# A change to a kernel

A Trainium2 kernel in raw Bass. Each change is traced through the code before it is run; then its result is given, and at the end why.

## The inputs

From the reference program:

~~~python
kernel_name = 'mk_seq_preln_d2_jaxref_r8_e9e58f'
~~~

The reference program's inputs, by name, type and shape:

~~~text
L0_attn_x: float32 [16, 256, 128]
L0_attn_Wq: float32 [128, 128]
L0_attn_bq: float32 [128]
L0_attn_Wk: float32 [128, 128]
L0_attn_bk: float32 [128]
L0_attn_Wv: float32 [128, 128]
L0_attn_bv: float32 [128]
L0_attn_Wg: float32 [128, 128]
L0_attn_bg: float32 [128]
L0_attn_Wo: float32 [128, 128]
L0_attn_bo: float32 [128]
L0_attn_gamma: float32 [128]
L0_attn_beta: float32 [128]
L0_ffn_gate_w: float32 [128, 64]
L0_ffn_gate_b: float32 [64]
L0_ffn_w1: float32 [64, 128, 512]
L0_ffn_b1: float32 [64, 512]
L0_ffn_w2: float32 [64, 512, 128]
L0_ffn_b2: float32 [64, 128]
L1_attn_W_kv_down: float32 [128, 128]
L1_attn_W_k_up: float32 [128, 128]
L1_attn_W_v_up: float32 [128, 128]
L1_attn_W_q: float32 [128, 128]
L1_attn_W_q_rope: float32 [128, 32]
L1_attn_W_k_rope: float32 [128, 32]
L1_attn_W_o: float32 [128, 128]
L1_ffn_Wr: float32 [8, 128]
L1_ffn_W1: float32 [8, 512, 128]
L1_ffn_W2: float32 [8, 128, 256]
~~~

## The kernel

This version passes the check below. Parts that the changes do not touch are left out, as marked.

~~~python
from contextlib import ExitStack
import numpy as np
import concourse.bass as bass
from concourse import mybir
ALU = mybir.AluOpType
ACT = mybir.ActivationFunctionType
AX = mybir.AxisListType
F32 = mybir.dt.float32
BF16 = mybir.dt.bfloat16
U32 = mybir.dt.uint32
U8 = mybir.dt.uint8
F16 = mybir.dt.float16
P = 128
B, T = 16, 256
NTOK = B * T
NT = NTOK // P
GT = 4
GN = GT * P
NG = NT // GT
# ... lines 20 to 25 left out
HB = P // 2
NB3 = 2 * P + 64
NCONST = 4
E0, K0, CAP, H0 = 64, 3, 64, 512
# ... lines 30 to 32 left out
NPAIR = E0 // 2
NH, HD, DR = 16, 8, 32
SCORE_SCALE = float(1.0 / np.sqrt(HD + DR))
ND = NH // 2
# ... lines 37 to 40 left out
KS = KM + 2
MASKED = -1e30
E1, K1, F1 = 8, 2, 256
REG = NTOK
ND1 = NTOK * K1 // P + E1
# ... lines 46 to 51 stand in the diff
UNITS = 2 * GB
F32R = mybir.dt.float32r
NROUND = E0 // RING
PX = P + 2
NPLACE = NTOK * K1
PAIRS = RING // 2
NQ = 4
class Chain:
    def __init__(self, eng, sem, group, n, base=0, first=0):
        self.eng, self.sem, self.base, self.n, self.k = eng, sem, group * n + base, n, first
    def __call__(self, ins):
        self.k += 1
        ins.then_inc(self.sem, 1)
        self.eng.wait_ge(self.sem, self.base + self.k)
    def end(self, last=None):
        last = self.n if last is None else last
        assert self.k == last, (self.k, last)
def after(g, n):
    return not isinstance(g, int) or g >= n
def within(g, n):
    return not isinstance(g, int) or g < n
class Group:
# ... lines 74 to 80 stand in the diff
            if there(k):
                stage(Group(j, p, k))
    full = lags // 2 + ahead
    for s in range(2 * full):
        step(s // 2, s % 2, lambda k: 0 <= s - k)
# ... lines 86 to 93 stand in the diff
    return g * (ND // 2) + (i - 3) // 2
def build(nc, x, first_w, first_b, w1, b1t, w2, b2, second_w, W1t, W2t, out, const, masks, rope):
    with ExitStack() as ctx:
        def sb(name, shape, dt=F32):
            return ctx.enter_context(nc.sbuf_tensor("sb_" + name, shape, dt))
# ... lines 99 to 103 left out
        rows1_in = nc.dram_tensor("rows1_in", [E1 * REG, PX], F32).ap()
        rows1_out = nc.dram_tensor("rows1_out", [NPLACE, P], F32).ap()
        pairbank = [ctx.enter_context(nc.psum_tensor(f"banks{i}", [P, 1024], F32)) for i in range(2)]
        bank = [pairbank[i // 2][:, i % 2 * 512:(i % 2 + 1) * 512] for i in range(4)]
        bank += [ctx.enter_context(nc.psum_tensor(f"bank{i}", [P, 512], F32)) for i in range(4, 8)]
        X = sb("X", [P, NT, P])
        cst = sb("cst", [P, 2 * P + E0 + ND1 + 3 * NT])
        iota_t = cst[:, 2 * P + E0:2 * P + E0 + ND1]
        iota128 = cst[:, 2 * P + E0 + ND1:2 * P + E0 + ND1 + NT]
        places, ids = (cst[:, 2 * P + E0 + ND1 + (1 + i) * NT:2 * P + E0 + ND1 + (2 + i) * NT] for i in range(2))
        ident = cst[:, 0:128]
# ... lines 115 to 117 left out
        ones = sb("ones", [P, P], BF16)
# ... lines 119 to 198 left out
        ones8 = sb("ones8", [P, E1])
# ... lines 200 to 202 left out
        gsum = sb("gsum", [P, NT])
# ... lines 204 to 223 left out
        xg = sb("xg", [P, 2, GT, PX])
# ... lines 225 to 231 left out
        ohp1 = sb("ohp1", [P, GT, K1, E1])
        M1 = sb("M1", [P, E1, GT + 1])
        M1b = sb("M1b", [P, E1, GT], BF16)
        before1 = sb("before1", [P, E1, GT + 1], BF16)
        within1 = sb("within1", [P, E1, GT + 1])
# ... lines 237 to 248 stand in the diff
        gw1 = sb("gw1", [P, NT, K1])
        xd = sb("xd", [P, NQ1, PX])
        dest = sb("dest", [P, LAP1], U32)
        xdT = sb("xdT", [P, 2, P])
        sg = sb("sg", [P, 2, F1])
        ac = sb("ac", [P, 2, F1])
        acT = sb("acT", [P, 2, F1])
        yd = sb("yd", [P, NQ1, P])
# ... lines 257 to 272 left out
        s_put = [sem("s_put0"), sem("s_put1")]
# ... lines 274 to 276 left out
        s_xs = [sem(f"s_xs{i}") for i in range(NQ)]
        s_xsTp, s_xsT, s_h, s_hs, s_hTp, s_hT, s_gT, s_yp, s_ys = (
            sem(n) for n in ("s_xsTp", "s_xsT", "s_h", "s_hs", "s_hTp", "s_hT", "s_gT", "s_yp", "s_ys"))
        s_yo = [sem(f"s_yo{i}") for i in range(NQ)]
        s_out = sem("s_out")
        s_w2c, s_pre = sem("s_w2c"), sem("s_pre")
        s_gexp, s_gsub = sem("s_gexp"), sem("s_gsub")
        s_gat = [sem("s_gat0"), sem("s_gat1")]
# ... lines 285 to 287 left out
        (s_xa, s_xaTp, s_xaT, s_foldp, s_fold, s_q1p, s_qh, s_ql, s_ropep, s_rt, s_kp, s_kh, s_kl, s_v1p, s_v1, s_rot, s_rh, s_rl,
         s_parts, s_max, s_maxr, s_ms, s_mTp, s_mT, s_st, s_exp, s_pv, s_raw, s_rawTp, s_norm,
         s_attTp, s_attT, s_wo1, s_x3, s_xg, s_xgTp, s_xgT, s_lg1, s_M1, s_pos1, s_row1) = (
            sem(n) for n in ("s_xa s_xaTp s_xaT s_foldp s_fold s_q1p s_qh s_ql s_ropep s_rt s_kp s_kh s_kl s_v1p s_v1 s_rot s_rh s_rl "
                             "s_parts s_max s_maxr s_ms s_mTp s_mT s_st s_exp s_pv s_raw s_rawTp s_norm "
                             "s_attTp s_attT s_wo1 s_x3 s_xg s_xgTp s_xgT s_lg1 s_M1 s_pos1 s_row1").split())
        s_fill, fill_from = [[sem(f"s_fill{i}") for i in range(RD)], s_yo], [0, 16 * (NPAIR // NQ)]
        s_shift = [sem(f"s_shift{i}") for i in range(RD)]
        s_scat1 = [sem("s_scat1_0"), sem("s_scat1_1")]
        s_put = s_put + s_scat1
        s_tok, tok_end = s_gat + s_put[:2], 16 * (NPAIR // NQ)
        put_from = [tok_end] * 2 + [16 * GT * K1 * (NG // 2)] * 2
        c_C, c_R, c_Q = c_W, c_F, c_H
        from_C, from_R, from_Q = 6 * NG, 2 * NG, 12 * NG
        c_T = sem("c_T")
        s_fin1, s_fin = s_name, s_oh
        s_tot, s_tiles = sem("s_tot"), sem("s_tiles")
        s_xmore, s_place, s_dest = (sem(n) for n in ("s_xmore", "s_place", "s_dest"))
        s_sg, s_ac, s_acTp = s_q, s_k, s_g
        s_acT, s_ydp, s_yd = (sem(n) for n in "s_acT s_ydp s_yd".split())
        s_choice, choice_from = s_w, 32 * NROUND
        s_scaled, ended = s_cross, NG
        s_zero1 = sem("s_zero1")
# ... lines 311 to 315 left out
        def stands_alone(eng):
            eng.sem_inc(s_step, 1)
# ... lines 318 to 320 left out
        def _(sp):
            sp.dma_start(X[:, 0:GT, :], x[0:GN, :].rearrange("(t p) d -> p t d", p=P)).then_inc(s_x, 16)
# ... lines 323 to 326 left out
            sp.dma_start(X[:, GT:NT, :], x[GN:NTOK, :].rearrange("(t p) d -> p t d", p=P)).then_inc(s_xmore, 16)
# ... lines 328 to 331 left out
            def weights(pair, i):
                e = pair * 2
                sp.dma_start(w1r[:, 2 * i:2 * i + 2, :], w1[bass.ds(e, 2)].rearrange("e d h -> d e h")).then_inc(s_w[i], 16)
                sp.dma_start(w2r[:, 2 * i:2 * i + 2].rearrange("p e c d -> p (e c) d"),
                             w2[bass.ds(e, 2)].rearrange("e (c p) d -> p (e c) d", p=P)).then_inc(s_w[i], 16)
            def store(pair, q):
                sp.wait_ge(s_ys, pair + 1)
                sp.dma_start(slots_out[bass.ds(pair * P, P), :], ys[:, q, :]).then_inc(s_yo[q], 16)
# ... lines 340 to 343 left out
            for a in range(8):
                sp.dma_start(z1[4 * a:4 * a + 4].rearrange("a p n -> p a n"), zrow[:].unsqueeze(1).broadcast_to([P, 4, 8 * PX])).then_inc(s_zero1, 16)
# ... lines 346 to 355 left out
            for q in range(NQ):
                sp.wait_ge(s_yo[q], 16 * (NPAIR // NQ))
# ... lines 358 to 368 left out
            def fill(grp, i, h):
# ... lines 370 to 373 left out
                if after(g, 1) or i >= RD:
                    sp.wait_ge(s_st, 4 * (g * ND + i - RD) + 2 + 2 * h)
# ... lines 376 to 379 left out
                if h == 0 and isinstance(g, int) and g == 1 and i == 4:
                    sp.dma_start(w1d[:], W1t.rearrange("p (e n) -> p e n", e=E1)).then_inc(s_w2c, 16)
# ... lines 382 to 385 left out
                return lambda grp: stage(grp, k, *args), lag
            slots_of = []
            for i in range(ND):
                slots_of += [on(i, 3, fill, 1), on(i, 4, fill, 0)]
# ... lines 390 to 399 stand in the diff
            def tile_after(t, q):
                sp.wait_ge(s_xsTp, NPAIR + t - NQ1 + 1)
                stands_alone(sp)
# ... lines 403 to 417 stand in the diff
                sp.wait_ge(s_put[q], put_from[q] + 16 * (ND1 // NQ1))
            for g in range(NG):
                sp.dma_start(choice[g].rearrange("p (t k) d -> p t (k d)", k=K1), rows_t[:, g * GT:(g + 1) * GT, :]
                             ).then_inc(s_choice[g], 16)
            for g in range(NG):
                sp.wait_ge(s_fin, ended + g + 1)
                sp.dma_start(out_t[:, g * GT:(g + 1) * GT, :], X[:, g * GT:(g + 1) * GT, :]).then_inc(s_out, 16)
            sp.wait_ge(s_out, 16 * NG)
        @block.gpsimd
        def _(pool):
# ... lines 428 to 431 left out
            def scale_shift(i, grp):
                g = grp.g
                mine = slice(None), bass.ds(g * GT, GT)
# ... lines 435 to 438 left out
                pool.tensor_tensor(shift, nm[:, i, :], scale, ALU.mult).then_inc(s_rs[i], 1)
            def beta(grp):
# ... lines 441 to 444 left out
                pool.tensor_tensor(xt, xt, beta_b.unsqueeze(1).broadcast_to([P, GT, P]), ALU.add).then_inc(s_beta, 1)
# ... lines 446 to 448 left out
            for p in range(2):
                pool.wait_ge(s_xfst[p], 16 * (NG // 2))
            for pair in range(NPAIR):
                q = pair % NQ
                if pair >= NQ:
                    pool.wait_ge(s_xsTp, pair - NQ + 1)
                pool.indirect_dma_start(
                    out=xs[:, q, :], out_offset=None, in_=xf_rows[:, :],
                    in_offset=bass.IndirectOffsetOnAxis(ap=sid[:, pair:pair + 1], axis=0),
                    bounds_check=NTOK - 1, oob_is_err=False).then_inc(s_tok[q], 16)
            for q in range(NQ):
                pool.wait_ge(s_yo[q], 16 * (NPAIR // NQ))
            def is_first(g):
                return isinstance(g, int) and g == 0
            def gather0(grp):
# ... lines 464 to 467 left out
                pool.tensor_copy(gidx[:, grp.par, :, 0:K0], gslot[:, bass.ds(grp.g * GT, GT), :]).then_inc(s_gidx, 1)
                pool.wait_ge(s_gidx, grp.g + 1)
                stands_alone(pool)
                for t in range(GT):
                    for k in range(K0):
                        pool.indirect_dma_start(
                            out=R[:, grp.par, t * K0 + k, :], out_offset=None, in_=slots_out[:, :],
                            in_offset=bass.IndirectOffsetOnAxis(ap=gidx[:, grp.par, t, k:k + 1], axis=0),
                            bounds_check=NSLOT0 - 1, oob_is_err=False).then_inc(s_gat[t // 2 if is_first(grp.g) else grp.par], 16)
            def power3(grp):
                if not is_first(grp.g):
                    scale_shift(3, grp)
            def power4(grp):
                g, p = grp.g, grp.par
                power(4, grp)
# ... lines 483 to 488 stand in the diff
                pool.wait_ge(s_place, g + 1)
# ... lines 490 to 510 stand in the diff
            def norm_in(grp):
                act.wait_ge(s_xnTp, grp.g + 1)
                act.activation(xnT[:], bank[0][:], ACT.Copy).then_inc(s_xnT, 1)
            def queries_keys(grp):
                g, p = grp.g, grp.par
# ... lines 516 to 519 left out
            def gate(grp):
                act.wait_ge(s_g, grp.g + 1)
                act.activation(G[:, grp.par], bank[1][:], ACT.Sigmoid, bias=bg_c).then_inc(s_ge, 1)
            def cross(grp):
                act.wait_ge(s_cross, grp.g + 1)
                act.activation(AXT[:], bank[4][:, 0:GB * P].rearrange("p (b n) -> p b n", b=GB), ACT.Copy).then_inc(s_axt, 1)
            def assembled(grp):
# ... lines 527 to 530 left out
                act.activation(AD[:, grp.par], bank[2][:], ACT.Copy).then_inc(s_ad, 1)
            def attended(grp):
                act.wait_ge(s_av, grp.g + 1)
                act.activation(OT[:], bank[3][:], ACT.Copy).then_inc(s_ot, 1)
            def state_values(grp):
# ... lines 536 to 539 left out
                act.activation(V[:, grp.par].rearrange("p t d -> p (t d)"), bank[3][:], ACT.Copy).then_inc(s_ve_, 1)
            def router_in0(grp):
                act.wait_ge(s_xfTp, grp.g + 1)
                act.activation(xfT[:], bank[7][:], ACT.Copy).then_inc(s_xfT, 1)
            def logits0(grp):
                act.wait_ge(s_lg, grp.g + 1)
                act.activation(lg[:].rearrange("p t e -> p (t e)"), bank[7][:, 0:GT * E0], ACT.Copy).then_inc(s_lgc, 1)
# ... lines 547 to 614 left out
            def norm1_in(grp):
                act.wait_ge(s_xaTp, grp.g + 1)
                act.activation(xaT[:], bank[2][:], ACT.Copy).then_inc(s_xaT, 1)
# ... lines 618 to 628 left out
            def upper(grp, side):
# ... lines 630 to 632 left out
                act.activation(qkh[:, side], bank[2][:], ACT.Copy).then_inc((s_qh, s_kh)[side], 1)
            def values_in(grp):
                act.wait_ge(s_v1p, grp.g + 1)
                act.activation(V1[:, grp.par, :, :, 0:HD], bank[2][:].rearrange("p (t h d) -> p t h d", t=GT, h=NH), ACT.Copy).then_inc(s_v1, 1)
            def shift_rows(grp, i):
                g, r = grp.g, i % RD
                act.wait_ge(s_mTp, g * ND + i + 1)
                if after(g, 1) or i >= 2:
                    act.wait_ge(s_shift[(i - 2) % RD], 32 * g + (16 * (1 + (i - 2) // RD) if i >= 2 else 0))
                act.activation(mT[:, i % 2, :], bank[7][0:16, 0:P], ACT.Copy).then_inc(s_mT, 1)
                act.wait_ge(s_mT, g * ND + i + 1)
                act.dma_start(SQ[KM:KS, 2 * r:2 * r + 2, :].bitcast(F32), mT[:, i % 2, :]).then_inc(s_shift[r], 16)
            def exponentials(grp, i, n):
                act.wait_ge(s_st, (grp.g * ND + i) * 4 + n + 1)
                act.activation(PT[:, i % 2, n, :], bank[4 + n % 2][:, P:512], ACT.Exp, scale=SCORE_SCALE).then_inc(s_exp, 1)
            def raw_out(grp, i):
                act.wait_ge(s_pv, grp.g * (ND // 2) + i // 2 + 1)
                act.activation(raw[:], bank[6][:], ACT.Copy).then_inc(s_raw, 1)
            def attended_in(grp):
                act.wait_ge(s_attTp, grp.g + 1)
                act.activation(attT[:], bank[3][:], ACT.Copy).then_inc(s_attT, 1)
            def router_in(grp):
                act.wait_ge(s_xgTp, grp.g + 1)
                act.activation(xgT[:], bank[3][:], ACT.Copy).then_inc(s_xgT, 1)
# ... lines 657 to 662 left out
            own, late = NOW - 1, NOW + 1
            early_on = {1: [(lambda grp: upper(grp, 0), own)], 3: [(lambda grp: upper(grp, 1), own)], 4: [(values_in, own)]}
            late_on = {0: [(norm1_in, own)], 1: [(attended_in, late)], 3: [(rope_upper, own)], 5: [(router_in, late)], 7: [(combined_norm, 1)]}
            slots_of = []
            for i in range(ND):
                k, lag = next_duo(i, 2)
                slots_of += [some(i, 0)] + early_on.get(i, []) + [some(i, 1)]
# ... lines 670 to 689 stand in the diff
                    if q + AHEAD < left:
# ... lines 691 to 707 stand in the diff
                    last = act.activation(scaled[g][:, t, :], choice[g][:, t * K1 + 1, :], ACT.Copy, scale=gw1[:, g * GT + t, 1:2])
                last.then_inc(s_scaled, 1)
        @block.vector
        def _(dve):
            dve.memset(mhalf[:], -0.5)
# ... lines 713 to 732 left out
            def moments(i, link):
# ... lines 734 to 739 left out
                dve.tensor_scalar(ve[:, i, :], mv[:, i, :, 1], EPS, None, ALU.add).then_inc(s_ve[i], 1)
# ... lines 741 to 985 left out
            def combined_moments(grp):
                moments(3, combined_links(grp, 1))
            def rotate(grp):
# ... lines 989 to 991 left out
            def rope_lower(grp):
# ... lines 993 to 995 left out
            def lower(grp, side):
                dve.wait_ge((s_qh, s_kh)[side], grp.g + 1)
                dve.tensor_tensor(qkl[:, side], bank[2][:], qkh[:, side].bitcast(F32), ALU.subtract).then_inc((s_ql, s_kl)[side], 1)
            def maxima(grp, i, n):
# ... lines 1000 to 1004 left out
                if n == UNITS - 1:
                    dve.wait_ge(s_maxr, u * UNITS + UNITS)
                    mm = m.rearrange("p h b c -> p (h b) c")
                    upper, lower = (ms[:, i % 2, 8 * j:8 * j + 8].rearrange("p (a c) -> p a c", c=2) for j in range(2))
                    dve.tensor_tensor(mm[:, :, 1], mm[:, :, 1], mm[:, :, 2], ALU.max).then_inc(s_ms, 1)
                    dve.wait_ge(s_ms, 3 * u + 1)
                    dve.tensor_scalar(upper, mm[:, :, 0:2], -1.0, None, ALU.mult).then_inc(s_ms, 1)
                    dve.wait_ge(s_ms, 3 * u + 2)
                    dve.scalar_tensor_tensor(lower, mm[:, :, 0:2], -1.0, upper.bitcast(F32), ALU.mult, ALU.subtract).then_inc(s_ms, 1)
            def divide(grp, m):
                g = grp.g
                n = g * (ND // 2) + m
                dve.wait_ge(s_rawTp, n + 1)
                if m == 0 and after(g, 1):
                    dve.wait_ge(s_attTp, g)
                v4 = bank[7][:].rearrange("p (c j b d) -> p c j b d", c=2, j=4, b=GB)
                dve.reciprocal(rec[:].rearrange("p c j b -> p (c j b)"), bank[7][:].rearrange("p (a d) -> p a d", d=32)[:, :, HD]).then_inc(s_norm, 1)
                dve.wait_ge(s_norm, 2 * n + 1)
                for c in range(2):
                    last = dve.tensor_tensor(
                        att[:, c::2, 4 * m * HD:4 * (m + 1) * HD].rearrange("p b (j d) -> p j b d", j=4),
                        v4[:, c, :, :, 0:HD], rec[:, c].unsqueeze(3).broadcast_to([P, 4, GB, HD]), ALU.mult)
                last.then_inc(s_norm, 1)
            def output_sums(grp):
# ... lines 1029 to 1033 left out
                dve.sem_inc(s_x3, 1)
                sums(4, link, xt)
                link.end(2)
            def output_moments(grp):
# ... lines 1038 to 1040 left out
            def output_norm(grp):
                g, p = grp.g, grp.par
                if after(g, 2):
                    dve.wait_ge(s_scat1[p], 16 * GT * K1 * grp.half)
                normalize(4, grp, X[:, bass.ds(g * GT, GT), :], xg[:, p, :, 0:P]).then_inc(s_xg, 1)
            def choose1(grp):
# ... lines 1047 to 1059 left out
            def count1(grp):
# ... lines 1061 to 1066 left out
                                       ixg.rearrange("p t k -> p (t k)").unsqueeze(2).broadcast_to([P, GT * K1, E1]), ALU.is_equal))
                oh_e = oh1[:].rearrange("p t k e -> p k e t")
                dve.tensor_tensor(M1b[:], oh_e[:, 0], oh_e[:, 1], ALU.add)
                link(dve.tensor_tensor(M1[:, :, 1:GT + 1], oh_e[:, 0], oh_e[:, 1], ALU.add))
                link(dve.tensor_tensor_scan(before1[:].rearrange("p e t -> p (e t)"), within1[:].rearrange("p e t -> p (e t)"),
# ... lines 1072 to 1077 stand in the diff
                ixg, posg = ixa[:, bass.ds(g * GT, GT), :], posa[:, bass.ds(g * GT, GT), :]
                dve.wait_ge(s_pos1, g + 1)
                dve.tensor_copy(M1[:, :, 0], before1[:, :, GT])
                link(dve.tensor_tensor(ohp1[:], oh1[:], bank[3][:, 256:256 + GT * E1].rearrange("p (e t) -> p t e", t=GT).unsqueeze(2)
                                       .broadcast_to([P, GT, K1, E1]), ALU.mult))
                link(dve.tensor_reduce(posg, ohp1[:], AX.X, ALU.add))
                if after(g, 2):
                    dve.wait_ge(s_scat1[p], 16 * GT * K1 * grp.half)
# ... lines 1086 to 1091 stand in the diff
                return lambda grp: maxima(grp, k, n), lag
            def division(i):
                return lambda grp: divide(grp, (i - 3) // 2 % (ND // 2)), NOW if i >= 3 else late
            def choices(k):
                def stage(grp):
                    if isinstance(grp.g, int) and grp.g == 1:
                        if k == K0 - 1:
                            combine(grp, 0, K0)
# ... lines 1100 to 1107 stand in the diff
            for i in range(ND):
                slots_of.append(unit(i, 2, 1))
# ... lines 1110 to 1145 stand in the diff
            def d_dest(t, q, lap):
                dve.wait_ge(s_xs[q % NQ1], 16 * (lap * (LAP1 // NQ1) + q // NQ1 + 1))
                if q >= LAP1 or not isinstance(lap, int) or lap:
                    dve.wait_ge(s_yd, t - LAP1 + NQ1 + 1)
                dve.scalar_tensor_tensor(dest[:, q % LAP1:q % LAP1 + 1], xd[:, q % NQ1, P + 1:PX], tl[:, 0, bass.ds(t, 1)],
                                         xd[:, q % NQ1, P:P + 1], ALU.not_equal, ALU.add).then_inc(s_dest, 1)
            def lap_of(lap, left=ND1):
                for q in range(LAP1):
                    t = lap * LAP1 + q
                    d_turn(t, q % 2)
                    if q + AHEAD < left:
# ... lines 1157 to 1170 stand in the diff
                    last = dve.scalar_tensor_tensor(X[:, g * GT + t, :], choice[g][:, t * K1, :], gw1[:, g * GT + t, 0:1],
                                                    X[:, g * GT + t, :], ALU.mult, ALU.add)
                last.then_inc(s_fin1, 1)
                dve.wait_ge(s_fin1, ended + g + 1)
                dve.wait_ge(s_scaled, ended + g + 1)
                xt = X[:, g * GT:(g + 1) * GT, :]
                dve.tensor_tensor(xt, xt, scaled[g], ALU.add).then_inc(s_fin, 1)
        @block.tensor
        def _(pe):
# ... lines 1180 to 1200 left out
            def state_values(grp):
# ... lines 1202 to 1206 left out
                for t in range(GT):
                    last = pe.matmul(bank[3][:, t * P:(t + 1) * P], xnT[:, t * P:(t + 1) * P], wv_sb[:], start=False, stop=True,
                                     skip_group_check=True)
# ... lines 1210 to 1213 left out
            def level(grp, lo, hi):
                g, p = grp.g, grp.par
                for lv in range(lo, hi):
# ... lines 1217 to 1230 left out
                    else:
                        for t in range(GT):
                            for h in range(2):
                                mine = slice(t * P + h * HB, t * P + (h + 1) * HB)
# ... lines 1235 to 1264 left out
            def output(grp):
                pe.wait_ge(s_ot, grp.g + 1)
                bias(bank[4][:], bo_r, GT, P)
                for t in range(GT):
                    last = pe.matmul(bank[4][:, t * P:(t + 1) * P], OT[:, t * P:(t + 1) * P], wo_sb[:], start=False, stop=True,
                                     skip_group_check=True)
# ... lines 1271 to 1279 left out
            def logits0(grp):
                pe.wait_ge(s_xfT, grp.g + 1)
                bias(bank[7][:, 0:GT * E0], gb_r, GT, E0)
                for t in range(GT):
                    last = pe.matmul(bank[7][:, t * E0:(t + 1) * E0], xfT[:, t * P:(t + 1) * P], gw_sb[:], start=False, stop=True,
                                     skip_group_check=True)
# ... lines 1286 to 1340 left out
            def ahead(lap, i, n):
# ... lines 1342 to 1393 left out
            def max_scores(grp, i, n):
# ... lines 1395 to 1406 left out
                pe.matmul(bank[b][:, P:3 * P], identb[:], maskq[:].rearrange("p a b -> p (a b)"), start=False, stop=True,
                          skip_group_check=True).then_inc(s_max, 1)
# ... lines 1409 to 1432 left out
            def values(grp, i):
                g, p = grp.g, grp.par
                pe.wait_ge(s_exp, (g * ND + i + 1) * 4)
                if i == 0:
                    pe.wait_ge(s_v1, g + 1)
                if i % 2 == 0 and (i or after(g, 1)):
                    pe.wait_ge(s_raw, g * (ND // 2) + i // 2)
                c0 = (i % 2) * T
                for n in range(4):
                    h, b = n // 2, n % 2
                    pe.matmul(bank[6][32 * n:32 * n + 32, c0:c0 + T], V1[:, p, 2 * b, 2 * i + h, :], PT[:, i % 2, n, P:3 * P],
                              start=True, stop=False, tile_position=(0, 32 * n), skip_group_check=True)
                for n in range(4):
                    h, b = n // 2, n % 2
                    last = pe.matmul(bank[6][32 * n:32 * n + 32, c0 + P:c0 + T], V1[:, p, 2 * b + 1, 2 * i + h, :], PT[:, i % 2, n, 0:P],
                              start=False, stop=True, tile_position=(0, 32 * n), skip_group_check=True)
                if i % 2:
                    last.then_inc(s_pv, 1)
            def turn_values(grp, m):
                g = grp.g
                n = g * (ND // 2) + m
                pe.wait_ge(s_raw, n + 1)
                pe.wait_ge(s_mT, g * ND + (2 * m + 5 if m < 2 or within(g, NG - 1) else ND))
                if m or after(g, 1):
                    pe.wait_ge(s_norm, 2 * n)
                for c in range(4):
                    at = (c % 2 * 2 + c // 2) * P
                    last = pe.transpose(bank[7][:, at:at + P], raw[:, c * P:(c + 1) * P], ident)
                last.then_inc(s_rawTp, 1)
            def attended_in(grp):
                g = grp.g
                pe.wait_ge(s_norm, 2 * (g + 1) * (ND // 2))
                if after(g, 1):
                    pe.wait_ge(s_row1, g)
# ... lines 1467 to 1469 left out
            def output1(grp):
# ... lines 1471 to 1474 left out
            def router_in(grp):
                g, p = grp.g, grp.par
                pe.wait_ge(s_xg, g + 1)
                pe.wait_ge(s_rl, g + 3 if within(g, NG - 2) else NG)
# ... lines 1479 to 1481 left out
            def logits1(grp):
# ... lines 1483 to 1485 left out
                last.then_inc(s_lg1, 1)
            def earlier1(grp):
                g = grp.g
                pe.wait_ge(s_M1, g + 1)
# ... lines 1490 to 1495 stand in the diff
            def on(i, n, stage, *args):
                k, lag = next_duo(i, n)
                return lambda grp: stage(grp, k, *args), lag
            def back(i):
# ... lines 1500 to 1505 left out
            slots_of = []
            for i in range(ND):
                slots_of += [on(i, 0, scores, 0), on(i, 2, max_scores, 1)]
                if i % 2:
                    slots_of.append(turned(i))
# ... lines 1511 to 1528 stand in the diff
                for c in range(2):
                    last = pe.transpose(bank[4 + p][:, c * P:(c + 1) * P], ac[:, p, c * P:(c + 1) * P], ident)
                last.then_inc(s_acTp, 1)
            def d_out(t, p, e, first):
                pe.wait_ge(s_acT, t + 1)
                if not first:
                    pe.wait_ge(s_yd, t - 1)
# ... lines 1536 to 1538 left out
                last.then_inc(s_ydp, 1)
            def expert(t):
                return pe.value_load(tli[0:1, 0, bass.ds(t, 1)], min_val=0, max_val=E1 - 1)
            def lap_of(lap, first=False, left=ND1):
                base = lap * LAP1
# ... lines 1544 to 1549 stand in the diff
                    if q + AHEAD + 1 < left:
                        d_in(t + AHEAD + 1, (q + AHEAD + 1) % NQ1, lap * (LAP1 // NQ1) + (q + AHEAD + 1) // NQ1)
# ... lines 1552 to 1564 stand in the diff
    cst = np.zeros((P, 2 * P + E0 + ND1 + 3 * NT), np.float32)
    cst[:, 0:P] = np.eye(P)
    cst[:, P:2 * P] = np.triu(np.ones((P, P)), 1)
    cst[:, 2 * P:2 * P + E0] = np.arange(E0)
    cst[:, 2 * P + E0:2 * P + E0 + ND1] = np.arange(ND1)
# ... lines 1570 to 1612 left out
~~~

## The check

Each version is built for the chip and then run in the instruction-level simulator with its race detector on. The run must end, and the outputs must be finite and agree with the reference within bounds. A version can fail by a data race, a semaphore race, a deadlock, NaN or inf, wrong values, a read of memory that it has not written, or a refusal by the build. The simulator fills memory that was never written with NaN and refuses most reads of bytes that still belong to an earlier tile.

## Change 1, to the kernel above

~~~diff
--- before.py
+++ after.py
@@ -46,6 +46,10 @@
 ND1 = (ND1 + 7) // 8 * 8
 LAP1 = 8
 NQ1 = 4
+EARLY = 40
+READY = 5
+AMONG = 32
+ROUTED = 11
 AHEAD = 2
 NOW = 3
 FILLS = 16 * 3
@@ -74,7 +78,7 @@
     def __init__(self, j, p, k):
         self.par, self.half = (p - k) % 2, j + (p - k) // 2
         self.g = self.half * 2 + self.par
-def steps(eng, stages, ahead=0):
+def steps(eng, stages, ahead=0, leave=0):
     lags = 1 + max(k for _, k in stages)
     def step(j, p, there):
         for stage, k in stages:
@@ -86,8 +90,10 @@
     with eng.Fori(full, NG // 2) as j:
         for p in range(2):
             step(j, p, lambda k: True)
-    for s in range(NG, NG + lags - 1):
+    for s in range(NG, NG + lags - 1 - leave):
         step(s // 2, s % 2, lambda k: s - k < NG)
+def counted(g):
+    return isinstance(g, int) and g in (READY, NG - 1)
 def next_duo(i, n):
     return ((i + n) % ND, NOW if i + n < ND else NOW - 1)
 def turned_pairs(g, i):
@@ -237,12 +243,15 @@
         srow1 = sb("srow1", [P, 2, GT, K1], U32)
         w1d = sb("w1d", [P, E1, 2 * F1])
         w2d = sb("w2d", [P, E1, 2, P])
+        counts = sb("counts", [P, 2, E1])
         ntile = sb("ntile", [P, E1])
+        used = sb("used", [P, E1])
+        more_used = sb("more_used", [P, E1])
         tend = sb("tend", [P, E1])
         tw = sb("tw", [P, E1])
         cmp1 = sb("cmp1", [P, E1, NT])
-        cmp2 = sb("cmp2", [P, ND1, E1])
-        cmp3 = sb("cmp3", [P, ND1, E1])
+        cmp2 = sb("cmp2", [P, EARLY, E1])
+        cmp3 = sb("cmp3", [P, EARLY, E1])
         tl = sb("tl", [P, 2, ND1])
         tli = sb("tli", [P, 2, ND1], mybir.dt.int32)
         gt1 = sb("gt1", [P, NT, K1])
@@ -390,10 +399,6 @@
                 if i in (1, 3):
                     slots_of.append(((lambda side: lambda grp: write_parts(grp, side))(i // 2), NOW - 1))
             steps(sp, slots_of, 1)
-            for p in range(2):
-                sp.wait_ge(s_scat1[p], 16 * GT * K1 * (NG // 2))
-            sp.wait_ge(s_zero1, 16 * 8)
-            sp.wait_ge(s_tiles, 1)
             def tile_in(t, q):
                 row = sp.value_load(tli[0:1, 1, bass.ds(t, 1)], min_val=0, max_val=E1 * REG - P)
                 sp.dma_start(xd[:, q, :], rows1_in[bass.ds(row, P), :]).then_inc(s_xs[q], 16)
@@ -403,15 +408,21 @@
                 sp.wait_ge(s_dest, t - NQ1 + 1)
                 stands_alone(sp)
                 tile_in(t, q)
+            for p in range(2):
+                sp.wait_ge(s_scat1[p], 16 * GT * K1 * ((READY + 2 - p) // 2))
+            sp.wait_ge(s_zero1, 16 * 8)
+            sp.wait_ge(s_tiles, 1)
             for q in range(NQ1):
                 tile_in(q, q)
-            for t in range(NQ1, NQ1 + AHEAD):
-                tile_after(t, t % NQ1)
-            with sp.Fori(0, ND1 // NQ1 - 2) as lap:
+            with sp.Fori(1, EARLY // NQ1) as lap:
                 for q in range(NQ1):
-                    tile_after(lap * NQ1 + q + NQ1 + AHEAD, (q + AHEAD) % NQ1)
-            for t in range(ND1 - NQ1 + AHEAD, ND1):
-                tile_after(t, t % NQ1)
+                    tile_after(lap * NQ1 + q, q)
+            for p in range(2):
+                sp.wait_ge(s_scat1[p], 16 * GT * K1 * (NG // 2))
+            sp.wait_ge(s_tiles, 2)
+            with sp.Fori(EARLY // NQ1, ND1 // NQ1) as lap:
+                for q in range(NQ1):
+                    tile_after(lap * NQ1 + q, q)
             out_t = out.rearrange("(t p) d -> p t d", p=P)
             rows_t = rows1_out.rearrange("(t p k) d -> p t (k d)", p=P, k=K1)
             for q in range(NQ1):
@@ -483,6 +494,10 @@
                 if after(g, 2):
                     pool.wait_ge(s_scat1[p], 16 * GT * K1 * grp.half)
                 pool.tensor_copy(xg[:, p, :, P], places[:, bass.ds(g * GT, GT)]).then_inc(s_place, 1)
+            def scatter_rows(p, t, k):
+                pool.indirect_dma_start(
+                    out=rows1_in[:, :], out_offset=bass.IndirectOffsetOnAxis(ap=srow1[:, p, t, k:k + 1], axis=0),
+                    in_=xg[:, p, t, :], in_offset=None, bounds_check=E1 * REG - 1, oob_is_err=False).then_inc(s_scat1[p], 16)
             def scatter1(grp):
                 g, p = grp.g, grp.par
                 pool.wait_ge(s_row1, g + 1)
@@ -490,21 +505,28 @@
                 stands_alone(pool)
                 for t in range(GT):
                     for k in range(K1):
-                        pool.indirect_dma_start(
-                            out=rows1_in[:, :], out_offset=bass.IndirectOffsetOnAxis(ap=srow1[:, p, t, k:k + 1], axis=0),
-                            in_=xg[:, p, t, :], in_offset=None, bounds_check=E1 * REG - 1, oob_is_err=False,
-                        ).then_inc(s_scat1[p], 16)
+                        scatter_rows(p, t, k)
             pool.wait_ge(s_zero1, 16 * 8)
-            steps(pool, [(power4, NOW + 1), (gather0, 0), (power3, 1), (scatter1, NOW + 1)], 1)
-            with pool.Fori(0, ND1 // LAP1) as lap:
+            steps(pool, [(power4, NOW + 1), (gather0, 0), (power3, 1), (scatter1, NOW + 1)], 1, leave=1)
+            last = Group(NG // 2 - 1, 1, 0)
+            def tile_out(t, q):
+                pool.wait_ge(s_dest, t + 1)
+                pool.wait_ge(s_yd, t + 1)
+                stands_alone(pool)
+                pool.indirect_dma_start(
+                    out=rows1_out[:, :], out_offset=bass.IndirectOffsetOnAxis(ap=dest[:, q:q + 1], axis=0),
+                    in_=yd[:, q % NQ1, :], in_offset=None, bounds_check=NPLACE - 1, oob_is_err=False).then_inc(s_put[q % NQ1], 16)
+            power4(last)
+            for t in range(AMONG):
+                if 0 <= t - ROUTED < GT * K1:
+                    if t == ROUTED:
+                        pool.wait_ge(s_row1, NG)
+                        pool.wait_ge(s_place, NG)
+                    scatter_rows(last.par, (t - ROUTED) // K1, (t - ROUTED) % K1)
+                tile_out(t, t % LAP1)
+            with pool.Fori(AMONG // LAP1, ND1 // LAP1) as lap:
                 for q in range(LAP1):
-                    t = lap * LAP1 + q
-                    pool.wait_ge(s_dest, t + 1)
-                    pool.wait_ge(s_yd, t + 1)
-                    stands_alone(pool)
-                    pool.indirect_dma_start(
-                        out=rows1_out[:, :], out_offset=bass.IndirectOffsetOnAxis(ap=dest[:, q:q + 1], axis=0),
-                        in_=yd[:, q % NQ1, :], in_offset=None, bounds_check=NPLACE - 1, oob_is_err=False).then_inc(s_put[q % NQ1], 16)
+                    tile_out(lap * LAP1 + q, q)
         @block.scalar
         def _(act):
             act.wait_ge(s_const, 16 * NCONST)
@@ -670,20 +692,20 @@
                 if i % 2 == 0:
                     slots_of.append(of_pair(i))
                 slots_of += [some(i, 2)] + late_on.get(i, []) + [some(i, 3), (shifts(k), lag)]
-            steps(act, slots_of, 1)
-            act.wait_ge(s_gsub, 2)
-            act.activation(gt1[:], gw1[:], ACT.Exp).then_inc(s_gexp, 1)
+            steps(act, slots_of, 1, leave=1)
+            last = Group(NG // 2 - 1, 1, 0)
             def d_in(t, p):
                 act.wait_ge(s_xsTp, NPAIR + t + 1)
-                act.activation(xdT[:, p], bank[p][:, 0:P], ACT.Copy).then_inc(s_xsT, 1)
+                act.activation(xdT[:, p], bank[0][:, 0:P], ACT.Copy).then_inc(s_xsT, 1)
             def d_silu(t, p):
                 act.wait_ge(s_h, NPAIR + t + 1)
-                act.activation(sg[:, p], bank[2 + p][:, F1:2 * F1], ACT.Silu).then_inc(s_sg, 1)
+                act.activation(sg[:, p], bank[1 + p][:, F1:2 * F1], ACT.Silu).then_inc(s_sg, 1)
             def d_out(t, p, q, wait):
                 act.wait_ge(s_ydp, t + 1)
                 if wait is not None:
                     act.wait_ge(s_put[q], put_from[q] + 16 * wait)
                 act.activation(yd[:, q], bank[6 + p][:, 0:P], ACT.Copy).then_inc(s_yd, 1)
+            among = {0: attended_in, 7: router_in}
             def lap_of(lap, wait, left=ND1):
                 for q in range(NQ1):
                     t, p = lap * NQ1 + q, q % 2
@@ -691,17 +713,24 @@
                         d_silu(t + AHEAD, p)
                     if q + AHEAD + 1 < left:
                         d_in(t + AHEAD + 1, 1 - p)
+                    if isinstance(t, int) and t in among:
+                        among[t](last)
                     d_out(t, p, q, wait)
+            raw_out(last, ND - 1)
             d_in(0, 0)
             d_in(1, 1)
             d_silu(0, 0)
             d_in(2, 0)
             d_silu(1, 1)
             lap_of(0, None)
-            with act.Fori(1, ND1 // NQ1 - 1) as lap:
+            for lap in range(1, AMONG // NQ1):
+                lap_of(lap, lap)
+            with act.Fori(AMONG // NQ1, ND1 // NQ1 - 1) as lap:
                 lap_of(lap, lap)
             lap_of(ND1 // NQ1 - 1, ND1 // NQ1 - 1, left=NQ1)
-            act.wait_ge(s_tiles, 2)
+            act.wait_ge(s_gsub, 2)
+            act.activation(gt1[:], gw1[:], ACT.Exp).then_inc(s_gexp, 1)
+            act.wait_ge(s_tiles, 3)
             for g in range(NG):
                 act.wait_ge(s_choice[g], choice_from + 16)
                 for t in range(GT):
@@ -1072,6 +1101,7 @@
                                             M1[:].rearrange("p e t -> p (e t)"), 0.0, ALU.mult, ALU.add))
                 dve.sem_inc(s_M1, 1)
                 link.end(7)
+            tiles = Chain(dve, c_T, 0, 33, base=8)
             def place1(grp):
                 g, p = grp.g, grp.par
                 link = Chain(dve, c_Q, g, 10, base=from_Q, first=7)
@@ -1086,6 +1116,42 @@
                 link(dve.scalar_tensor_tensor(srow1[:, p], ixg, float(REG), posg, ALU.mult, ALU.add))
                 dve.sem_inc(s_row1, 1)
                 link.end()
+                if counted(g):
+                    tiles(dve.tensor_copy(counts[:, int(g > READY)], bank[3][:, 384:384 + E1]))
+            def first_tiles(grp):
+                if not (isinstance(grp.g, int) and grp.g == NG - 1):
+                    return
+                tiles(dve.tensor_scalar(counts[:, 0], counts[:, 0], 1.0 - P, None, ALU.add))
+                tiles(dve.tensor_tensor(cmp1[:], counts[:, 0].unsqueeze(2).broadcast_to([P, E1, NT]),
+                                        iota128.unsqueeze(1).broadcast_to([P, E1, NT]), ALU.is_gt))
+                tiles(dve.tensor_reduce(ntile[:], cmp1[:], AX.X, ALU.add))
+                tiles(dve.tensor_tensor_scan(tend[:], ones8[:], ntile[:], 0.0, ALU.mult, ALU.add))
+                dve.tensor_scalar(tw[:], ntile[:], -float(P), float(REG), ALU.mult, ALU.add)
+                tiles(dve.tensor_tensor(used[:], ntile[:], tend[:], ALU.subtract))
+                tiles(dve.tensor_scalar(used[:], used[:], float(EARLY), 0.0, ALU.add, ALU.max))
+                tiles(dve.tensor_tensor(used[:], used[:], ntile[:], ALU.min))
+                dve.memset(more_used[:, E1 - 1:E1], 0.0)
+                tiles(dve.tensor_tensor(more_used[:, 0:E1 - 1], used[:, 1:E1], used[:, 0:E1 - 1], ALU.subtract))
+            def list_tiles(n, t0):
+                mine = slice(t0, t0 + n)
+                tiles(dve.tensor_tensor(cmp2[:, 0:n], tend[:].unsqueeze(1).broadcast_to([P, n, E1]),
+                                        iota_t[:, 0:n].unsqueeze(2).broadcast_to([P, n, E1]), ALU.is_le))
+                tiles(dve.tensor_tensor(cmp3[:, 0:n], cmp2[:, 0:n], tw[:].unsqueeze(1).broadcast_to([P, n, E1]), ALU.mult))
+                dve.tensor_reduce(tl[:, 0, mine], cmp2[:, 0:n], AX.X, ALU.add)
+                tiles(dve.tensor_reduce(tl[:, 1, mine], cmp3[:, 0:n], AX.X, ALU.add))
+                tiles(dve.scalar_tensor_tensor(tl[:, 1, mine], iota_t[:, 0:n], float(P), tl[:, 1, mine], ALU.mult, ALU.add))
+            def name_tiles(n, t0):
+                mine = slice(t0, t0 + n)
+                tiles(dve.tensor_scalar(tl[:, 0, mine], tl[:, 0, mine], float(E1 - 1), None, ALU.min))
+                dve.tensor_copy(tli[:, 0, mine], tl[:, 0, mine])
+                tiles(dve.tensor_scalar(tli[:, 1, mine], tl[:, 1, mine], float(E1 * REG - P), None, ALU.min))
+                dve.sem_inc(s_tiles, 1)
+            def early_list(grp):
+                if isinstance(grp.g, int) and grp.g == NG - 1:
+                    list_tiles(EARLY, 0)
+            def early_names(grp):
+                if isinstance(grp.g, int) and grp.g == NG - 1:
+                    name_tiles(EARLY, 0)
             own, late = NOW - 1, NOW + 1
             def unit(i, ahead, n):
                 k, lag = next_duo(i, ahead)
@@ -1100,8 +1166,8 @@
                     else:
                         combine(grp, k, k + 1)
                 return stage, 1
-            amid = {1: [(lambda grp: lower(grp, 0), own)], 2: [(rotate, own)], 3: [(lambda grp: lower(grp, 1), own)], 4: [(rope_lower, own)],
-                    6: [(combined_moments, 1)], 7: [(count1, late)]}
+            amid = {0: [(first_tiles, NOW)], 5: [(early_list, NOW)], 1: [(lambda grp: lower(grp, 0), own)], 2: [(rotate, own)], 3: [(lambda grp: lower(grp, 1), own)], 4: [(rope_lower, own)],
+                    6: [(early_names, NOW), (combined_moments, 1)], 7: [(count1, late)]}
             behind = {0: [choices(0)], 1: [choices(1)], 2: [(output_sums, late)], 3: [(output_moments, late)], 4: [(output_norm, late)],
                       5: [choices(2), (combined_sums, 1)], 6: [(choose1, late)], 7: [(place1, late)]}
             slots_of = []
@@ -1110,36 +1176,28 @@
                 if i % 2:
                     slots_of.append(division(i))
                 slots_of += [unit(i, 2, 2)] + amid.get(i, []) + [unit(i, 2, 3)] + behind.get(i, []) + [unit(i, 3, 0)]
-            steps(dve, slots_of, 1)
-            link = Chain(dve, c_T, 0, 15, base=8)
-            link(dve.tensor_tensor(gw1[:], gt1[:], gt1[:, :, 0:1].broadcast_to([P, NT, K1]), ALU.subtract))
-            dve.sem_inc(s_gsub, 1)
-            dve.wait_ge(s_tot, 1)
-            link(dve.tensor_copy(ntile[:], bank[0][:, 0:E1]))
-            link(dve.tensor_tensor(cmp1[:], ntile[:].unsqueeze(2).broadcast_to([P, E1, NT]),
-                                   iota128.unsqueeze(1).broadcast_to([P, E1, NT]), ALU.is_gt))
-            link(dve.tensor_reduce(ntile[:], cmp1[:], AX.X, ALU.add))
-            link(dve.tensor_tensor_scan(tend[:], ones8[:], ntile[:], 0.0, ALU.mult, ALU.add))
-            link(dve.tensor_scalar(tw[:], ntile[:], -float(P), float(REG), ALU.mult, ALU.add))
-            link(dve.tensor_tensor(cmp2[:], tend[:].unsqueeze(1).broadcast_to([P, ND1, E1]),
-                                   iota_t.unsqueeze(2).broadcast_to([P, ND1, E1]), ALU.is_le))
-            link(dve.tensor_tensor(cmp3[:], cmp2[:], tw[:].unsqueeze(1).broadcast_to([P, ND1, E1]), ALU.mult))
-            dve.tensor_reduce(tl[:, 0], cmp2[:], AX.X, ALU.add)
-            link(dve.tensor_reduce(tl[:, 1], cmp3[:], AX.X, ALU.add))
-            link(dve.scalar_tensor_tensor(tl[:, 1], iota_t, float(P), tl[:, 1], ALU.mult, ALU.add))
-            link(dve.tensor_scalar(tl[:, 0], tl[:, 0], float(E1 - 1), None, ALU.min))
-            dve.tensor_copy(tli[:, 0], tl[:, 0])
-            link(dve.tensor_scalar(tli[:, 1], tl[:, 1], float(E1 * REG - P), None, ALU.min))
-            dve.sem_inc(s_tiles, 1)
-            dve.wait_ge(s_gexp, 2)
-            link(dve.tensor_tensor(gsum[:], gt1[:, :, 0], gt1[:, :, 1], ALU.add))
-            link(dve.reciprocal(gsum[:], gsum[:]))
-            link(dve.tensor_tensor(gw1[:], gt1[:], gsum[:].unsqueeze(2).broadcast_to([P, NT, K1]), ALU.mult))
-            dve.sem_inc(s_tiles, 1)
-            link.end()
+            steps(dve, slots_of, 1, leave=1)
+            last = Group(NG // 2 - 1, 1, 0)
+            def tiles_left(grp):
+                tiles(dve.tensor_tensor(cmp1[:], counts[:, 1].unsqueeze(2).broadcast_to([P, E1, NT]),
+                                        iota128.unsqueeze(1).broadcast_to([P, E1, NT]), ALU.is_gt))
+                tiles(dve.tensor_reduce(ntile[:], cmp1[:], AX.X, ALU.add))
+                tiles(dve.tensor_tensor(ntile[:], ntile[:], used[:], ALU.subtract))
+            def places_left(grp):
+                tiles(dve.tensor_tensor_scan(tend[:], ones8[:], ntile[:], 0.0, ALU.mult, ALU.add))
+                tiles(dve.tensor_tensor(tw[:], more_used[:], ntile[:], ALU.subtract))
+                tiles(dve.tensor_scalar(tw[:], tw[:], float(P), float(REG), ALU.mult, ALU.add))
+                dve.tensor_scalar(used[:, 0:1], used[:, 0:1], float(P), None, ALU.mult)
+            def late_list(grp):
+                list_tiles(ND1 - EARLY, EARLY)
+                tiles(dve.tensor_scalar(tl[:, 1, EARLY:], tl[:, 1, EARLY:], used[:, 0:1], None, ALU.add))
+            def late_names(grp):
+                name_tiles(ND1 - EARLY, EARLY)
+                tiles(dve.tensor_tensor(gw1[:], gt1[:], gt1[:, :, 0:1].broadcast_to([P, NT, K1]), ALU.subtract))
+                dve.sem_inc(s_gsub, 1)
             def d_act(t, p):
                 dve.wait_ge(s_sg, ended + t + 1)
-                dve.tensor_tensor(ac[:, p], bank[2 + p][:, 0:F1], sg[:, p], ALU.mult).then_inc(s_ac, 1)
+                dve.tensor_tensor(ac[:, p], bank[1 + p][:, 0:F1], sg[:, p], ALU.mult).then_inc(s_ac, 1)
             def d_turn(t, p):
                 dve.wait_ge(s_acTp, ended + t + 1)
                 dve.tensor_copy(acT[:, p], bank[4 + p][:, 0:F1]).then_inc(s_acT, 1)
@@ -1157,14 +1215,26 @@
                         d_act(t + AHEAD, q % 2)
                     if q + AHEAD + 1 < left:
                         d_dest(t + AHEAD + 1, q + AHEAD + 1, lap)
+                    if isinstance(t, int) and t in among:
+                        among[t](last)
+            among = {1: output_sums, 2: output_moments, 5: output_norm, 8: choose1, 9: count1, 10: place1, 11: tiles_left, 12: places_left,
+                     13: late_list, 14: late_names}
+            divide(last, ND // 2 - 1)
             for t in range(AHEAD + 1):
                 d_dest(t, t, 0)
             d_act(0, 0)
             d_act(1, 1)
-            lap_of(0)
-            with dve.Fori(1, ND1 // LAP1 - 1) as lap:
+            for lap in range(AMONG // LAP1):
+                lap_of(lap)
+            with dve.Fori(AMONG // LAP1, ND1 // LAP1 - 1) as lap:
                 lap_of(lap)
             lap_of(ND1 // LAP1 - 1, left=LAP1)
+            dve.wait_ge(s_gexp, 2)
+            tiles(dve.tensor_tensor(gsum[:], gt1[:, :, 0], gt1[:, :, 1], ALU.add))
+            tiles(dve.reciprocal(gsum[:], gsum[:]))
+            tiles(dve.tensor_tensor(gw1[:], gt1[:], gsum[:].unsqueeze(2).broadcast_to([P, NT, K1]), ALU.mult))
+            dve.sem_inc(s_tiles, 1)
+            tiles.end()
             for g in range(NG):
                 dve.wait_ge(s_choice[g], choice_from + 16)
                 for t in range(GT):
@@ -1490,6 +1560,8 @@
                 if after(g, 1):
                     pe.wait_ge(s_row1, g)
                 dst = bank[3][:, 256:256 + GT * E1]
+                if counted(g):
+                    pe.matmul(bank[3][:, 384:384 + E1], ones[:], before1[:, :, GT], start=True, stop=True, skip_group_check=True)
                 pe.matmul(dst, tri[:], M1b[:].rearrange("p e t -> p (e t)"), start=True, stop=False)
                 pe.matmul(dst, ones[:], before1[:, :, 0:GT], start=False, stop=True).then_inc(s_pos1, 1)
             own, late = NOW - 1, NOW + 1
@@ -1511,18 +1583,17 @@
                 slots_of += early_on.get(i, []) + [on(i, 0, scores, 1), on(i, 2, max_scores, 2), back(i), on(i, 2, max_scores, 3),
                                                    on(i, 0, scores, 2)] + late_on.get(i, [])
                 slots_of += [on(i, 0, scores, 3), on(i, 3, max_scores, 0), on(i, 2, turn_maxima)]
-            steps(pe, slots_of, 1)
-            pe.wait_ge(s_row1, NG)
-            pe.matmul(bank[0][:, 0:E1], ones[:], before1[:, :, GT], start=True, stop=True).then_inc(s_tot, 1)
+            steps(pe, slots_of, 1, leave=1)
+            last = Group(NG // 2 - 1, 1, 0)
             pe.wait_ge(s_w2c, 96)
             pe.wait_ge(s_tiles, 1)
             def d_in(t, q, lap):
-                p = q % 2
                 pe.wait_ge(s_xs[q], 16 * (lap + 1))
-                pe.transpose(bank[p][:, 0:P], xd[:, q, 0:P], ident).then_inc(s_xsTp, 1)
+                pe.wait_ge(s_xsT, NPAIR + lap * NQ1 + q)
+                pe.transpose(bank[0][:, 0:P], xd[:, q, 0:P], ident).then_inc(s_xsTp, 1)
             def d_hidden(t, p, e):
                 pe.wait_ge(s_xsT, NPAIR + t + 1)
-                pe.matmul(bank[2 + p][:], xdT[:, p], w1d[:, bass.ds(e, 1), :].rearrange("p o n -> p (o n)"), start=True, stop=True
+                pe.matmul(bank[1 + p][:], xdT[:, p], w1d[:, bass.ds(e, 1), :].rearrange("p o n -> p (o n)"), start=True, stop=True
                           ).then_inc(s_h, 1)
             def d_turn(t, p):
                 pe.wait_ge(s_ac, ended + t + 1)
@@ -1544,6 +1615,8 @@
                 experts = [expert(base + q) for q in range(AHEAD + 1)]
                 for q in range(LAP1):
                     t, p = base + q, q % 2
+                    if isinstance(t, int) and t in among:
+                        among[t](last)
                     d_turn(t, p)
                     if q + AHEAD < left:
                         d_hidden(t + AHEAD, p, experts[q + AHEAD])
@@ -1552,13 +1625,19 @@
                         if q + 1 < LAP1:
                             experts.append(expert(t + AHEAD + 1))
                     d_out(t, p, experts[q], first and q < 2)
+            among = {0: attended_in, 1: output1, 7: router_in, 8: logits1, 10: earlier1}
+            values(last, ND - 1)
             d_in(0, 0, 0)
             d_in(1, 1, 0)
             d_hidden(0, 0, expert(0))
+            turn_values(last, ND // 2 - 1)
             d_in(2, 2, 0)
             d_hidden(1, 1, expert(1))
             lap_of(0, first=True)
-            with pe.Fori(1, ND1 // LAP1 - 1) as lap:
+            for lap in range(1, AMONG // LAP1):
+                lap_of(lap)
+            pe.wait_ge(s_tiles, 2)
+            with pe.Fori(AMONG // LAP1, ND1 // LAP1 - 1) as lap:
                 lap_of(lap)
             lap_of(ND1 // LAP1 - 1, left=LAP1)
 def constants():
~~~

### Trace

1. The diff, hunk by hunk.
 - Constants EARLY=40, READY=5, AMONG=32, ROUTED=11. `steps` gains `leave`, and `counted(g)` is new.
 - SBUF: `counts`, `used`, `more_used` are added; `cmp2`/`cmp3` shrink from 72 to 40 rows.
 - SP: tiles 0..39 load after part of `s_scat1` and `s_tiles`≥1, and tiles 40..71 after the rest.
 - Pool: `leave=1`, then `power4(last)`, `tile_out` for 32 unrolled tiles, and the last group's scatters from t=11.
 - ScalarE: `leave=1`, `raw_out(last)`, banks 0 and 1+p, `among` at t=0 and 7, and the gate Exp moved to the end.
 - VectorE: the `tiles` chain on `c_T`, two tile lists, and the last group's routing in `among`.
 - TensorE: a count matmul into `bank[3][:, 384:392]`, d_in on bank 0, d_hidden on banks 1 and 2, and `among`.

2. Sizes: NT=32, NG=8, ND=8 and ND1=72. On VectorE the largest lag is 4, so lags=5 and full=3. Steps 0..5 are Python, 6..7 are in the Fori, and the tail is 8..11. `leave=1` drops step 11, where only lag 4 has a live group (7). Group 5 at lag 4 falls at step 9 and group 7 at lag 3 falls at step 10, both Python ints. So `counted` and `first_tiles` fire.

3. Does `Chain(dve, c_T, 0, 33, base=8)` add up? Count copy 1, first_tiles 8, list 4, names 2, second count copy 1, tiles_left 3, places_left 3, late_list 4+1, late_names 2+1, end 3. The sum is 33, so `tiles.end()` holds.

4. Are there always 40 full tiles after group 5? There are 6·512·2 = 6144 rows; at most 8·127 are in partial tiles, leaving at least 5128, so at least 41 tiles. The late row is `t'*128` plus the sum of `(more_used-ntile)*P+REG` plus `used[0]*P`. This telescopes to e·REG + 128·(used[e] + t' − tend[e−1]), which is right. Surplus tiles clamp to the last rows as before.

5. Can bank 3 be overwritten before the count copy? `dve.sem_inc(s_row1, 1)` stands before the copy, and TensorE's attended_in for group 6 waits for `s_row1`≥6. It also waits for `s_norm`≥56, an increment of divide(6, 3). VectorE issues that divide after the copy, and the Chain has already waited for the copy. For group 7 the printed dispatch uses banks 0, 1, 2, 4..7. The count matmul's start clears bits and not data, as the Trainium skill's PSUM page states, and it precedes the other group. The suspicion closes on `pe.wait_ge(s_norm, 2 * (g + 1) * (ND // 2))`.

6. Bank 0 now has one slot. `pe.wait_ge(s_xsT, NPAIR + lap * NQ1 + q)` waits for the preceding copy. ScalarE does in(t+2) in the turn before TensorE needs it for in(t+3), so no cycle arises there. Banks 1+p are reused only after `s_ac` is waited for in d_turn.

7. Start of the dispatch: values(last), in0, in1, hidden0, turn_values(last). ScalarE runs `raw_out(last, 7)` first, which values(last) meets. VectorE's divide(last, 3) waits for `s_rawTp`, which turn_values gives. SP needs only `s_tiles`≥1, from step 10, and scatters through group 5. This part advances.

8. Who counts on `s_scat1`? The kept lines read `s_put = s_put + s_scat1` and `put_from = [tok_end] * 2 + [16 * GT * K1 * (NG // 2)] * 2`. Thus s_put[2] is s_scat1[0] and s_put[3] is s_scat1[1], with base 16·4·2·4 = 512 for both. In the old order all scatters were issued before the first output DMA. Now tiles go out before group 7 is scattered, so the base needs a check.

9. Values on s_scat1[1] when the dispatch starts: groups 1, 3 and 5 give 3·128 = 384. Group 7 has parity 1 and is scattered only inside Pool's unrolled loop, at t=11..18. On s_scat1[0], groups 0, 2, 4 and 6 give 512, since group 6 at lag 4 falls at step 10, which is kept.

10. ScalarE first trips: lap 0 has `wait` None, so d_out(0..3) pass without a put wait. Lap 1 has wait=1:
 - t=4, q=0: s_put[0] ≥ tok_end+16, met by tile_out(0).
 - t=5, q=1: the same for tile_out(1).
 - t=6, q=2: s_scat1[0] ≥ 528, met by 512 plus tile_out(2).
 - t=7, q=3: s_scat1[1] ≥ 528.
 By then that semaphore has 384 plus 16 from tile_out(3), which is 400.

11. Can anything else raise it to 528? tile_out(7) would add 16, but `pool.wait_ge(s_yd, t + 1)` asks for `s_yd`≥8, the increment of the blocked d_out(7). Group 7's eight scatters would add 128, giving exactly 528. They stand after tile_out(7), (8), (9) and (10) in Pool's program, and also behind `pool.wait_ge(s_row1, NG)`.

12. Could `s_row1`=8 or the scatters come early by another path? place1(last) runs on VectorE at t=10, and the scatters are on the Pool queue behind the wait on `s_yd`≥8. No other printed instruction increments s_scat1[1]. The cycle is: ScalarE d_out(7) waits for the group 7 scatters, Pool is held at tile_out(7), and Pool waits for d_out(7). Timing does not alter it. Lines 311 to 315 are left out, and the printed use of `put_from[q] + 16 * wait` with `s_put[q]` rests on the lists quoted.

13. Do the interleaved stages themselves reach t=7? `power4(last)` needs output_moments, at VectorE t=2. output_norm at t=5 waits for s_scat1[1] ≥ 384, which is met. d_dest(8) waits for `s_yd`≥5, given by d_out(4) after tile_out(0). ScalarE's router_in at t=7 waits for TensorE's router_in, issued at the head of its t=7 once `s_xg` is 8. So ScalarE gets to d_out(7) and stops there.

14. A second fault from the same sharing: SP's later wait for s_scat1[0] and [1] ≥ 512 can be met partly by tile_out increments instead of scatters. SP reaches it only after tile 39, whose load needs `s_dest`≥36, so it lies behind the stop.

15. Ranking: the cycle at tile 7 holds on every schedule and comes first; the ambiguous SP wait comes later and is never reached. The tile arithmetic, chain count and bank moves close. The forecast is that the run stops with ScalarE waiting for 528 on s_scat1[1] and Pool waiting for `s_yd`≥8.

Verdict before the run: it deadlocks (chance of passing: 4 in 100).

### Result

The version deadlocked.

~~~text
DeadlockException: Deadlock detected!
simulate(): machine quiescent with 9 timeline(s) still parked — deadlock:
  Core 0: ACT waits for PL, PL waits for ACT.
  The program has branches, so an instruction said to be still to come may never run.
  Core 0: ACT is stuck at I-4105 (Activation, kernel.py:707): s_scat1_1 (Sem245) is 400 and must be >= 528. PL I-1949 (DMACopy, kernel.py:516) would add 16, but comes 2 instructions after I-1946, where PL is stuck; 16 more instructions would add to it.
  Core 0: PL is stuck at I-1946 (EventSemaphore, just before kernel.py:516): s_yd (Sem254) is 7 and must be >= 8. ACT I-4105 (Activation, kernel.py:707) would add 1, but ACT is stuck at it; 32 more instructions would add to it.
  Core 0: PE is stuck at I-15882 (FusedRegOps, just before kernel.py:1596): s_xsT (Sem170) is 43 and must be >= 44. ACT I-4109 (Activation, kernel.py:699) would add 1, but comes 2 instructions after I-4105, where ACT is stuck; 28 more instructions would add to it.
  Core 0: DVE is stuck at I-7739 (TensorTensor, kernel.py:1200): s_q (Sem119) is 18 and must be >= 19. ACT I-4107 (Activation, kernel.py:702) would add 1, but comes 1 instruction after I-4105, where ACT is stuck; 29 more instructions would add to it.
  Core 0: SP is stuck at I-852 (EventSemaphore, just before kernel.py:403): s_dest (Sem251) is 11 and must 
~~~

## Trying a fix

Steps 8 to 12 found this: ACT has 400 of 528 on `s_scat1_1`, PL 7 of 8 on `s_yd`. Step 14's sharing is cured too. Output slots 2 and 3 need other semaphores; `s_shift[0]` and `[1]` finish at `32 * NG`, both awaited in `shift_rows`.

~~~diff
--- before.py
+++ after.py
@@ -304,7 +304,7 @@
         s_shift = [sem(f"s_shift{i}") for i in range(RD)]
         s_scat1 = [sem("s_scat1_0"), sem("s_scat1_1")]
-        s_put = s_put + s_scat1
+        s_put = s_put + s_shift[:2]
         s_tok, tok_end = s_gat + s_put[:2], 16 * (NPAIR // NQ)
-        put_from = [tok_end] * 2 + [16 * GT * K1 * (NG // 2)] * 2
+        put_from = [tok_end] * 2 + [32 * NG] * 2
         c_C, c_R, c_Q = c_W, c_F, c_H
         from_C, from_R, from_Q = 6 * NG, 2 * NG, 12 * NG
~~~

Tile 7 then waits for 256 + 16, which `tile_out(3)` supplies, and `s_scat1` counts scatters alone, so SP's waits for 512 are exact. No semaphore is added. The base 256 rests on the printed waits of `shift_rows`; a left-out user of `s_shift` is the small risk. The larger one is a fault hidden behind tile 7: the last group's routing, the second tile list, or a data race between early loads and late scatters. Chance of passing: 77 in 100.

The patched version stopped with an error in the simulator.

~~~text
RuntimeError: Attempt to update semaphore #240 s_shift0 in software dma but it must start at 0 and instead its value is 256
~~~

### A second try, on top of the first

The first try's diagnosis is not contradicted, but its patch fell short: the simulator rejects the semaphore before the old stop can be tested. `s_shift0` holds 256 because ACT's `act.dma_start` in `shift_rows` raised it; a software DMA's semaphore must start at 0. `tile_out` issues from Pool, so a semaphore that already stands above 0 there must have been raised from 0 by Pool DMAs only. The printed users of `s_gat` are such: the pair gathers give each 8 increments, `tok_end` = 128. Group 0 in `gather0` gives six more to each, 96. Groups 2, 4, 6 add 3·192 to `s_gat[0]`, and groups 1, 3, 5, 7 add 4·192 to `s_gat[1]`. The ends are 800 and 992, from which output slots 2 and 3 must count.

~~~diff
--- before.py
+++ after.py
@@ -304,7 +304,7 @@
         s_shift = [sem(f"s_shift{i}") for i in range(RD)]
         s_scat1 = [sem("s_scat1_0"), sem("s_scat1_1")]
-        s_put = s_put + s_shift[:2]
+        s_put = s_put + s_gat
         s_tok, tok_end = s_gat + s_put[:2], 16 * (NPAIR // NQ)
-        put_from = [tok_end] * 2 + [32 * NG] * 2
+        put_from = [tok_end] * 2 + [tok_end + 8 * GT * K0 + 16 * GT * K0 * (NG // 2 - 1 + i) for i in range(2)]
         c_C, c_R, c_Q = c_W, c_F, c_H
         from_C, from_R, from_Q = 6 * NG, 2 * NG, 12 * NG
~~~

The bases become 800 and 992, so ACT's tile 7 waits for 1008, given by `tile_out(3)`. Both semaphores were started by Pool DMAs from 0, and `s_scat1` stays free of output increments. VectorE's combining of groups 6 and 7 likely waits for the full counts before the dispatch; those lines are left out. A fault hidden behind tile 7, in the routing or the second tile list, remains the main risk. Chance of passing: 80 in 100.

The patched version passed the check.

The run passed: the cycle at tile 7 is gone, and no further fault showed behind it in the routing or the second tile list. The patched version was not run on a chip. The patch cures the fault and gives up no overlap of the change: it adds no wait and no semaphore. That VectorE has counted all of `s_gat` before the first output DMA remains a guess at left-out lines, as the forecast said.

## Why change 1 failed

The deciding rule comes from the code: a base may count only increments that do not depend on the waiting instruction itself or on what its engine issues after it. A chip would hang as well (not run), since the cycle is in the program's own waits; the Trainium skill's page on debugging hangs lists unsatisfiable semaphore waits as a cause.

In the kernel before the change, `steps(pool, ...)` issued every scatter before the first output DMA, which protected the base.

The first try's run showed a separate rule of the simulator: a semaphore must be at 0 when the first software DMA updates it. It need not be at 0 again later: the second try counts on from 800 and 992 on `s_gat`, whose printed increments all come from Pool's DMAs.

The trace in hindsight. The forecast was right. Step 8 found the sharing, and steps 9 to 12 decided it.

Step 7 is false in "SP needs only `s_tiles`≥1": SP also has `sp.wait_ge(s_zero1, 16 * 8)`. Nothing follows from it.

Step 13's "`power4(last)` needs output_moments" rests on left-out lines. The result settles its conclusion, since ACT did reach the wait for 528.

Step 14's second fault, which step 15 repeats and the first try sets out to cure, does not follow. The load of tile 39 needs `s_dest`≥36, `d_dest` for tile 35 needs `s_yd`≥32, and `d_out` for t=30 and t=31 each wait for 512+16·7 = 624 on their `s_scat1` semaphore. At most seven outputs (112) can have been issued on each by then, so all 512 of the scatters must have landed before SP reaches its wait. The patched version separates the two counts all the same.

To carry over. When a change moves some producers of a shared semaphore past the start of its next use, recompute the base that the next use adds, and check that those producers do not stand behind an instruction that itself needs the waiting instruction, or a later one of the same engine, to complete.
